# A change to a kernel

A Trainium2 kernel in raw Bass. Each change is traced through the code before it is run; then its result is given, and at the end why.

## The kernel

This version passes the check below. Parts that the changes do not touch are left out, as marked.

~~~python
from contextlib import ExitStack
import numpy as np
import concourse.bass as bass
from concourse import mybir
ALU = mybir.AluOpType
ACT = mybir.ActivationFunctionType
AX = mybir.AxisListType
F32 = mybir.dt.float32
BF16 = mybir.dt.bfloat16
P = 128
B = 4
S = 256
QT = S // P
D = 128
L = 1601
HA, DA = 2, 64
HX, DX = 16, 8
HF = 512
FJ = HF // P
EPS = 1e-5
UB = 4
KT_FULL = L // P
LAST = L - KT_FULL * P
KT = KT_FULL + 1
UNITS = B * UB
GU = 2 * KT
EB = 3
PB = 13
KC = 4
CW = (L + 3) // KC
LP = KC * CW
MU = 4 * QT * KC
NR = 4
K_PART = (0, 1, 2, 0, 1, 0)
Q_PART = (0, 0, 0, 1, 1, 2)
TERMS = len(K_PART)
RUNS = ((0, 3), (3, 5), (5, 6))
TR = TERMS * DX
MR = 3
KR = MR + TR
HALF = P // 2
VW = DX + 1
VQ = 4 * VW
TWO_ONES = np.array([0x3F803F80], np.uint32).view(np.float32)[0]
VT = UB * VQ
VPAD = KT * VT + 32 - VW
W_COLS, C_COLS = {}, {}
def _columns(table, items):
    at = 0
    for name, width in items:
        table[name] = (at, at + width)
        at += width
    return at
W_N = _columns(W_COLS, [("Wk", D), ("bq", 1), ("bk", 1), ("bv", 1), ("bo", D), ("wq", D), ("wqs", D), ("wk", D), ("wks", D),
                        ("wv", D), ("wo", D), ("Wq", D), ("Wv", D),
                        ("Wo", D), ("W1", HF), ("W2", FJ * D), ("b1", FJ), ("b2", D), ("scale", 1)])
C_N = _columns(C_COLS, [("ident", P), ("pow", 2 * B), ("eps", QT), ("zero", 1),
                        ("cos", 2 * S), ("sin", 2 * S), ("mask", 3 * P),
                        ("select", 16), ("blocks", 4), ("pick", 3 * P), ("ones", L), ("zeros", S)])
W_FIRST = W_COLS["Wv"][1]
C_FIRST = C_COLS["zero"][1]
C_HELD = C_COLS["pick"][1]
def constants():
    c = np.zeros((P, C_N), np.float32)
    def put(name, v):
        a, b = C_COLS[name]
        c[:v.shape[0], a:b] = v.reshape(v.shape[0], b - a)
    put("ident", np.eye(P, dtype=np.float32))
    theta = np.exp(np.log(np.float32(10000.0)) * np.arange(DA // 2, dtype=np.float32) / np.float32(DA))
    angle = np.arange(S, dtype=np.float32)[None, :] * theta.astype(np.float32)[:, None]
    row = np.arange(P)
    scale = np.float32(DA ** -0.25)
    cos = np.cos(angle)[(row % DA) // 2] * scale
    sin = np.sin(angle)[(row % DA) // 2] * scale * np.where(row % 2, 1.0, -1.0)[:, None]
    put("cos", np.concatenate([cos, cos], 1).astype(np.float32))
    put("sin", np.concatenate([sin, sin], 1).astype(np.float32))
    causal = np.where(np.tril(np.ones((P, P), bool)), 0.0, -1e30).astype(np.float32)
    put("mask", np.concatenate([causal, np.zeros((P, P), np.float32), causal], 1))
    put("pow", np.full((P, 2 * B), -0.5, np.float32))
    put("eps", np.full((P, QT), EPS, np.float32))
    select = np.zeros((P, 4, 4), np.float32)
    for g, first in enumerate((1, 2, 9, 10)):
        for i in range(4):
            select[first + 2 * i, g, i] = 1.0
    put("select", select)
    put("blocks", np.eye(4, dtype=np.float32))
    pick = np.zeros((P, 2, 3, P), np.uint16)
    for hp in range(2):
        for par in range(2):
            for t, part in enumerate(Q_PART):
                for d in range(DX):
                    pick[2 * DX * par + 2 * d + hp, hp, part, HALF * par + MR + DX * t + d] = 0x3F80
    put("pick", pick.view(np.float32))
    put("ones", np.full((MR, L), TWO_ONES, np.float32))
    return c
SIDE = {
    (3, 0): [("ctx", 3)],
    (3, 1): [("prep", "ln1", 2)], (3, 4): [("prep", "xT", 2)], (3, 7): [("prep", "qk", 2)], (3, 9): [("prep", "qks", 2)],
    (0, 1): [("prep", "e0", 1), ("prep", "e1", 1)], (0, 4): [("prep", "soft", 1)], (0, 5): [("prep", "v", 1)],
    (0, 6): [("prep", "pn", 1)], (0, 7): [("post", "OT", -1)], (0, 9): [("post", "Wo", -1), ("prep", "K0", 2)], (0, 10): [("prep", "pT0", 1), ("prep", "pT1", 1)], (0, 11): [("prep", "K1", 2)],
    (0, 12): [("prep", "av", 1)],
    (1, 0): [("prep", "K2", 2)], (1, 1): [("prep", "wo", 1), ("post", "x3T", -1)], (1, 3): [("prep", "K3", 2)],
    (1, 4): [("prep", "store0", 2)], (1, 6): [("prep", "x2T", 1)],
    (1, 8): [("prep", "q", 1), ("prep", "store1", 2)], (1, 9): [("prep", "split", 1)],
    (1, 11): [("post", "low", -1)],
    (2, 0): [("prep", "V0", 2)], (2, 3): [("prep", "V1", 2)], (2, 6): [("prep", "V2", 2)], (2, 8): [("prep", "V3", 2)],
    (2, 9): [("prep", "load", 1)],
}
SIDE_LAST = {
    (0, 7): [("post", "OT", -1)], (0, 9): [("post", "Wo", -1)], (1, 0): [("post", "x3T", -1)], (1, 3): [("post", "low", -1)],
    (3, 5): [("post", "h0", -1)], (3, 8): [("post", "h1", -1)],
}
HIDDEN_AT = (11, 3)
HIDDEN = (("post", "h0", 0), "M", "M", ("post", "h1", 0), "M", "M", "PV", "M", "M", ("post", "h0", 1), "M", "M", "PV",
          ("post", "h1", 1), "M", "M", "PV")
OUT_AT = {(11, 8): ("post", "out", 0), (11, 11): ("post", "out", 1)}
FIRST = [("keep", 20), ("ln1", 0), ("ln1", 1), ("xT", 0), ("qk", 0), ("qks", 0), ("K0", 0), ("K1", 0), ("keep", 5),
         ("e0", 0), ("e1", 0), ("soft", 0), ("pn", 0), ("K2", 0), ("K3", 0), ("store0", 0), ("v", 0), ("xT", 1), ("keep", 6),
         ("qk", 1), ("pT0", 0), ("pT1", 0), ("av", 0), ("store1", 0), ("wo", 0), ("U0", 0), ("U1", 0), ("U2", 0), ("U3", 0),
         ("keep", 3), ("ln2", 0), ("x2T", 0), ("q", 0), ("split", 0), ("qks", 1), ("keep", 3), ("pick", 0),
         ("U4", 0), ("U5", 0), ("U6", 0), ("load", 0), ("keep", 2)]
BETWEEN = (("K0",), ("K1",), ("K2",), ("K3", "store0"), ("V0",), ("V1",), ("V2",), ("V3", "store1"))
TAIL = (("post", "G0", 2), ("post", "OT", 3), ("post", "G1", 2), ("post", "Wo", 3), ("post", "out", 2), ("keep", 4),
        ("post", "ln3", 3), ("post", "x3T", 3), ("post", "low0", 3), ("post", "low1", 3), ("post", "low2", 3),
        ("post", "g0", 3), ("post", "g1", 3), ("post", "g2", 3), ("post", "g3", 3), ("post", "last", 3))
AHEAD = (14, 13, 7, 10)
AHEAD_AT = {1: 6, 13: 18, 14: 14, 15: 10}
COUNT = ((2, 1, 2, 2, 2, 2, 2, 2, 2, 2, 3, 2, 2), (3, 3, 2, 3, 2, 3, 3, 3, 3, 2, 2, 3, 3),
         (3, 3, 3, 3, 3, 3, 3, 3, 2, 2, 3, 2, 3), (3, 2, 2, 3, 3, 3, 2, 2, 3, 2, 2, 2, 2))
COUNT_AT = {0: (3, 2, 3, 3, 2, 3, 3, 3, 2, 2, 2, 2, 3), 11: (2, 2, 2, 12, 2, 2, 2, 2, 2, 2, 2, 2, 2),
            12: (2, 2, 2, 3, 2, 2, 2, 2, 2, 2, 3, 2, 2), 13: (2, 2, 3, 2, 2, 2, 2, 3, 2, 2, 2, 2, 2),
            14: (3, 3, 2, 3, 2, 3, 2, 2, 2, 0, 0, 0, 0), 15: (0,) * KT}
TURN_AT = (11, 11, 11, 10)
def ahead(v):
    return AHEAD_AT.get(v, AHEAD[v % UB])
def max_head(k):
    return 1 - k % 2
def sums_due(v, t):
    g, h = KT * v + t, KT * HIDDEN_AT[0] + HIDDEN_AT[1]
    due = range(g - 3, g) if g == h else () if g in (h + 1, h + 2) else range(g - 3, g - 2)
    return [("PV", *divmod(i, KT)) for i in due if i >= 0]
def unit_plan(v):
    b, u = divmod(v, UB)
    count = COUNT_AT.get(v, COUNT[u])
    todo = [("M", v + 1, k) for k in range(ahead(v + 1), MU) if v + 1 < UNITS]
    todo += [("M", v + 2, k) for k in range(ahead(v + 2)) if v + 2 < UNITS]
    assert len(todo) == sum(count), (v, len(todo), sum(count))
    plan = []
    for t in range(KT):
        now, todo = todo[:count[t]], todo[count[t]:]
        first = 1 - max_head(now[0][2]) if now else 0
        for n, par in enumerate((first, 1 - first)):
            plan.append(("S", v, t, n, 0, par))
            plan += now[:1]
            now = now[1:]
            plan.append(("S", v, t, n, 1, par))
        sums = sums_due(v, t)
        if (v, t) == HIDDEN_AT:
            for what in HIDDEN:
                plan.append(now.pop(0) if what == "M" else sums.pop(0) if what == "PV" else what)
        plan += now
        if t == 4 and v:
            plan.append(("norm", v - 1))
        if t == TURN_AT[u] and v + 1 < UNITS:
            plan.append(("mT", v + 1))
        for *what, off in (SIDE if b < B - 1 else SIDE_LAST).get((u, t), []):
            if 0 <= b + off < B:
                plan.append((*what, b + off))
        if (v, t) in OUT_AT:
            plan.append(OUT_AT[v, t])
        plan += sums
    assert not todo
    return plan
def start_plan():
    plan = [what if what[0] == "keep" else ("prep", *what) for what in FIRST]
    for i in range(MU // 4):
        plan += [("M", 0, k) for k in range(4 * i, 4 * i + 4)] + [("prep", name, 1) for name in BETWEEN[i]]
    plan += [("ctx", 2)]
    return plan + [("M", 1, k) for k in range(4)] + [("keep", 3), ("mT", 0)] + [("M", 1, k) for k in range(4, ahead(1))] + [("keep", 2)]
def end_plan():
    return [("PV", UNITS - 1, t) for t in range(KT - 3, KT)] + [("norm", UNITS - 1), *TAIL]
START_PLAN = start_plan()
END_PLAN = end_plan()
PLAN = START_PLAN + [item for v in range(UNITS) for item in unit_plan(v)] + END_PLAN
ORDER = {item[1:3] + item[5:]: item[3] for item in PLAN if item[0] == "S"}
NO_SLOT = ("ln1", "ln2", "ln3", "soft", "store0", "store1", "split", "pn", "low", "load", "G0", "G1", "last")
def ring_slots():
    slots, used, held, at = {}, [0] * NR, [], 0
    for item in PLAN:
        if item in BANKS or item[0] not in ("M", "mT", "norm", "prep", "post") or item[1] in NO_SLOT:
            continue
        if item == ("post", "out", 2):
            held = []
        while at % NR in held:
            at += 1
        slots[item] = at % NR, used[at % NR]
        if item in (("post", "h0", 2), ("post", "h1", 2)):
            held.append(at % NR)
        used[at % NR] += 1
        at += 1
    return slots
def score_banks():
    banks = {}
    for item in PLAN:
        if item[0] == "S" and item[4] == 0:
            banks[item[:4]] = len(banks)
        elif item in HIDDEN:
            banks[item] = len(banks)
    return banks
BANKS = score_banks()
RING = ring_slots()
def last_values(b):
    return ("prep", "V3" if b else "U6", b)
def value_tiles(name):
    width = 4 if name[0] == "V" else 2
    t0 = width * int(name[1])
# ... lines 217 to 219 left out
def decoder_kernel(nc, x, ctx_t, weights, consts, out):
    k_rows = nc.dram_tensor("k_rows", (B, TERMS, D, L), BF16, kind="Internal").ap()
    ffn_rows = nc.dram_tensor("ffn_rows", (B, 16, D), F32, kind="Internal").ap()
    q_rows = nc.dram_tensor("q_rows", (B, TERMS, D, S), BF16, kind="Internal").ap()
    with ExitStack() as ctx:
        def sb(name, shape, dt=F32):
            return ctx.enter_context(nc.sbuf_tensor(name, shape, dt))
        def sem(name):
            return ctx.enter_context(nc.semaphore(name))
        w_sb = sb("w_sb", [P, W_N])
        c_sb = sb("c_sb", [P, C_HELD])
        def W(name):
            return w_sb[:, W_COLS[name][0]:W_COLS[name][1]]
        def C(name, rows=P):
            return c_sb[0:rows, C_COLS[name][0]:C_COLS[name][1]]
# ... lines 235 to 237 left out
        x_all = sb("x_all", [P, B, QT, D])
# ... lines 239 to 275 left out
        v_aug = sb("v_aug", [P, 3, VPAD])
        k_unit = sb("k_unit", [P, UB, 2 * L], BF16)
        q_unit = sb("q_unit", [P, UB, 2, S], BF16)
        probs = sb("probs", [P, PB, 2 * S])
        part_max = sb("part_max", [P, 2, QT, 2, 2, KC])
        neg_max = sb("neg_max", [P, 2, QT * 4])
        max_rest = sb("max_rest", [P, QT * 4])
        max_parts = sb("max_parts", [P, QT * 4, 3], BF16)
# ... lines 284 to 298 left out
        y_out = sb("y_out", [P, 2, QT, D])
        ring = [ctx.enter_context(nc.psum_tensor(f"ring{i}", [P, 512], F32)) for i in range(NR)]
        score = [ctx.enter_context(nc.psum_tensor(f"score{i}", [P, 512], F32)) for i in range(EB)]
        wsum = ctx.enter_context(nc.psum_tensor("wsum", [P, 512], F32))
        weights_in = sem("weights_in")
        out_weights_in = sem("out_weights_in")
        consts_in = sem("consts_in")
        tables_in = sem("tables_in")
        x_in = sem("x_in")
        pads_set = sem("pads_set")
        ones_in = sem("ones_in")
        ident_set = sem("ident_set")
        still_set = sem("still_set")
        bq_set = sem("bq_set")
        filled = [sem(f"filled{i}") for i in range(NR)]
        drained = [sem(f"drained{i}") for i in range(NR)]
# ... lines 315 to 317 left out
        rstd1_set = sem("rstd1_set")
# ... lines 319 to 350 left out
        y_free = sem("y_free")
        unit_max_done = sem("unit_max_done")
        max_split = sem("max_split")
# ... lines 354 to 358 left out
        block = ctx.enter_context(nc.Block())
        @block.sync
        def _(sp):
            sp.dma_start(x_all[:, :, :, :].rearrange("p b q d -> p (b q) d"),
                         x.rearrange("b (q p) d -> p (b q) d", p=P)).then_inc(x_in, 16)
            sp.dma_start(c_sb[:, 0:C_FIRST], consts[:, 0:C_FIRST]).then_inc(consts_in, 16)
            sp.dma_start(w_sb[:, 0:W_FIRST], weights[:, 0:W_FIRST]).then_inc(weights_in, 16)
            sp.dma_start(ctx_sb[:, 0, 0:L], ctx_t[0, :, :]).then_inc(ctx_in[0], 16)
            sp.dma_start(c_sb[:, C_FIRST:C_HELD], consts[:, C_FIRST:C_HELD]).then_inc(tables_in, 16)
            sp.dma_start(ctx_sb[:, 1, 0:L], ctx_t[1, :, :]).then_inc(ctx_in[1], 16)
            for par in range(2):
                ones = consts[0:MR, C_COLS["ones"][0]:C_COLS["ones"][1]]
# ... lines 371 to 465 left out
        def _(pool):
            g = nc.gpsimd
            g.memset(ctx_sb[:, :, L:LP], 0.0)
            g.memset(v_aug[:, :, :].rearrange("p b n -> p (b n)"), 1.0).then_inc(pads_set, 1)
            g.memset(y_out[:, :, :, :], 0.0).then_inc(y_free, 16)
            pool.wait_ge(consts_in, 16)
            for i, (t0, t1) in enumerate(((0, QT), (QT, B * QT))):
                pool.wait_ge(mv1_set, t1)
                g.tensor_scalar(var1[:, t0:t1], mv1[:, :, :, 1].rearrange("p b q -> p (b q)")[:, t0:t1], EPS, None, ALU.add)\
                    .then_inc(var1_set, 1)
                pool.wait_ge(var1_set, i + 1)
                g.tensor_tensor(rstd1[:, :, :].rearrange("p b q -> p (b q)")[:, t0:t1], var1[:, t0:t1],
                                C("pow")[:, t0:t1], ALU.pow).then_inc(rstd1_set, 1)
            pool.wait_ge(weights_in, 16)
            g.tensor_scalar(bq_scaled[:, :], W("bq"), DX ** -0.5, None, ALU.mult).then_inc(bq_set, 1)
            def first_part(to, src):
                return g.tensor_tensor(to, src, C("zero").to_broadcast([P, src.shape[1]]), ALU.add)
            for item in PLAN:
                kind = item[0]
                if kind == "M" and item[2] == MU - 1 and item[1]:
                    v = item[1]
                    pool.wait_ge(unit_max_done, v + 1)
                    s, n = RING["mT", v - 1]
                    pool.wait_ge(drained[s], n + 1)
                    first_part(max_parts[:, :, 0], neg_max[:, v % 2, :]).then_inc(max_split, 1)
                    pool.wait_ge(max_split, 4 * v + 1)
                    g.tensor_tensor(max_rest[:, :], neg_max[:, v % 2, :], max_parts[:, :, 0], ALU.subtract)\
# ... lines 493 to 497 left out
                        .then_inc(max_split, 1)
                elif kind == "prep":
                    name, b = item[1:]
                    if name == "ln1" and b:
                        s, n = RING["prep", "xT", b - 1]
                        pool.wait_ge(filled[s], n + 1)
                        pool.wait_ge(rstd1_set, 2)
                        for q in range(QT):
                            last = g.tensor_scalar(xn1[:, q, :], x_all[:, b, q, :], mv1[:, b, q, 0:1],
                                                   rstd1[:, b, q:q + 1], ALU.subtract, ALU.mult)
                        last.then_inc(xn1_done, 1)
                    elif name == "K1" or name == "K3" and b:
                        h = int(name[1]) // 2
                        cols = slice(2 * CW * h, 2 * CW * (h + 1))
                        s, n = RING[item]
                        pool.wait_ge(drained[s], n + 1)
                        if b == 1:
                            pool.wait_ge(first_keys_written, 32 * len(RUNS))
# ... lines 516 to 598 left out
        def _(dve):
            v_ = nc.vector
            v_.memset(still[:, :], 0.0).then_inc(still_set, 1)
            dve.wait_ge(x_in, 16)
            for tiles in (range(QT), range(QT, B * QT)):
                for i in tiles:
                    v_.bn_stats(stats1[:, i, :], x_all[:, i // QT, i % QT, :]).then_inc(stats1_set, 1)
                for i in tiles:
                    dve.wait_ge(stats1_set, i + 1)
                    v_.bn_aggr(mv1[:, i // QT, i % QT, :], stats1[:, i, :]).then_inc(mv1_set, 1)
            dve.wait_ge(consts_in, 16)
            v_.tensor_copy(ident_bf[:, :], C("ident")).then_inc(ident_set, 1)
            def take(item):
                s, n = RING[item]
                dve.wait_ge(filled[s], n + 1)
                return s, n
            def wait_drained(item):
                s, n = RING[item]
                dve.wait_ge(drained[s], n + 1)
            def maximum(item):
                v, k = item[1:]
                par = v % 2
                hp, q, c, head = k // (2 * QT * KC), k // (2 * KC) % QT, k // 2 % KC, max_head(k)
                s, n = take(item)
                v_.tensor_reduce(part_max[:, par, q, head, hp, c:c + 1], ring[s][:, 0:CW], AX.X, ALU.max)\
                    .then_inc(drained[s], 1)
                if k == MU - 1:
                    dve.wait_ge(drained[s], n + 1)
                    v_.tensor_reduce(neg_max[:, par, :],
                                     part_max[:, par, :, :, :, :].rearrange("p q a h c -> p (q a h) c"),
                                     AX.X, ALU.max, negate=True).then_inc(unit_max_done, 1)
                    if v == 0:
                        zero = C("zero").to_broadcast([P, 4 * QT])
                        dve.wait_ge(unit_max_done, 1)
                        v_.tensor_tensor(max_parts[:, :, 0], neg_max[:, 0, :], zero, ALU.add).then_inc(max_split, 1)
                        dve.wait_ge(max_split, 1)
                        v_.tensor_tensor(max_rest[:, :], neg_max[:, 0, :], max_parts[:, :, 0], ALU.subtract)\
                            .then_inc(max_split, 1)
                        dve.wait_ge(max_split, 2)
                        v_.tensor_tensor(max_parts[:, :, 1], max_rest[:, :], zero, ALU.add).then_inc(max_split, 1)
                        dve.wait_ge(max_split, 3)
                        v_.tensor_tensor(max_parts[:, :, 2], max_rest[:, :], max_parts[:, :, 1], ALU.subtract)\
                            .then_inc(max_split, 1)
            def norm(item):
                b, u = divmod(item[1], UB)
                s, n = take(item)
                got = ring[s][:, 0:S].rearrange("p (q j c) -> p q j c", q=QT, j=4)
                v_.reciprocal(unit_rsum[:, u % 2, :, :], got[:, :, :, DX]).then_inc(unit_rsum_done, 1)
                dve.wait_ge(unit_rsum_done, item[1] + 1)
                for q in range(QT):
                    last = v_.tensor_tensor(
                        x_ctx[:, q, 4 * DX * u:4 * DX * (u + 1)].rearrange("p (j c) -> p j c", j=4),
                        got[:, q, :, 0:DX], unit_rsum[:, u % 2, q, :].unsqueeze(2).to_broadcast([P, 4, DX]), ALU.mult)
                last.then_inc(drained[s], 1)
            def prep(item):
                name, nb = item[1:]
                if name == "ln1" and nb == 0:
                    dve.wait_ge(rstd1_set, 1)
                    for q in range(QT):
                        last = v_.tensor_scalar(xn1[:, q, :], x_all[:, nb, q, :], mv1[:, nb, q, 0:1],
# ... lines 659 to 674 left out
                    v_.tensor_tensor(energy[:, h, :], ring[s][:, 0:3 * P], C("mask"), ALU.add)\
# ... lines 676 to 679 left out
                        v_.tensor_reduce(neg_rowmax[:, 0, :], energy[:, :, 0:P], AX.X, ALU.max, negate=True)
                        v_.tensor_reduce(neg_rowmax[:, 1, :], energy[:, :, P:3 * P], AX.X, ALU.max, negate=True)\
                            .then_inc(rowmax_done, 1)
                elif name == "K3" and nb == 0:
                    cols = slice(2 * CW, 4 * CW)
                    wait_drained(item)
                    v_.tensor_copy(k_parts[:, 0, cols], k_full[:, cols]).then_inc(k_split[1], 1)
                    dve.wait_ge(k_split[1], 1)
                    v_.tensor_tensor(k_rest[:, cols], k_full[:, cols], k_parts[:, 0, cols], ALU.subtract)\
# ... lines 689 to 801 left out
            def take(item):
                s, n = RING[item]
                act.wait_ge(filled[s], n + 1)
                return s, n
# ... lines 806 to 823 left out
            def prep(item):
                name, nb = item[1:]
                if name in ("xT", "av", "x2T"):
                    s, n = take(item)
                    to = {"xT": xn1_t, "av": attn_out_t, "x2T": xn2_t}[name]
                    a_.activation(to[:, :], ring[s][:, 0:S], ACT.Copy).then_inc(drained[s], 1)
                elif name == "v":
                    s, n = take(item)
                    a_.activation(v_self[:, :, :].rearrange("p q d -> p (q d)"), ring[s][:, 0:S], ACT.Copy)\
                        .then_inc(drained[s], 1)
                elif name == "soft":
                    act.wait_ge(rowmax_done, nb + 1)
                    for q in range(QT):
                        cols = slice(0, P) if q == 0 else slice(P, 3 * P)
                        for h in range(HA):
                            last = a_.activation(prob_self[:, h, cols], energy[:, h, cols], ACT.Exp,
                                                 bias=neg_rowmax[:, q, h:h + 1], accum_out=prob_sum[:, q, h:h + 1])
                    last.then_inc(soft_done, 1)
                elif name in ("pT0", "pT1"):
                    s, n = take(item)
                    a_.activation(prob_self_t[:, int(name[2]), :], ring[s][:, 0:3 * P], ACT.Copy)\
                        .then_inc(drained[s], 1)
                elif name in ("K0", "K1", "K2", "K3"):
                    c = int(name[1])
                    if nb:
                        act.wait_ge(k_split[c // 2], 4 * nb)
                    s, n = take(item)
                    a_.activation(k_full[:, CW * c:CW * (c + 1)], ring[s][:, 0:CW], ACT.Identity, bias=W("bk"))\
                        .then_inc(drained[s], 1)
                elif name[0] in "UV":
                    if name[1] == "0":
                        act.wait_ge(pads_set, 1)
                        if nb > 2:
                            act.wait_ge(pv_done, KT * UB * (nb - 2))
                    t0, tn, short = value_tiles(name)
                    s, n = take(item)
                    if tn:
                        last = a_.activation(v_aug[:, nb % 3, VT * t0:VT * (t0 + tn)]
                                             .rearrange("p (n c) -> p n c", c=VW)[:, :, 0:DX],
                                             ring[s][:, 0:D * tn].rearrange("p (n c) -> p n c", c=DX), ACT.Copy)
                    if short:
                        last = a_.activation(v_aug[0:LAST, nb % 3, VT * KT_FULL:VT * KT]
                                             .rearrange("p (n c) -> p n c", c=VW)[:, :, 0:DX],
                                             ring[s][0:LAST, D * tn:D * (tn + 1)]
                                             .rearrange("p (n c) -> p n c", c=DX), ACT.Copy)
                    last.then_inc(drained[s], 1)
                elif name == "pick":
                    s, n = take(item)
                    a_.activation(q_unit[:, 0, :, :].rearrange("p h n -> p (h n)"), ring[s][:, :], ACT.Copy)\
                        .then_inc(drained[s], 1)
                elif name == "q":
                    act.wait_ge(bq_set, 1)
                    s, n = take(item)
                    a_.activation(q_full[:, :], ring[s][:, 0:S], ACT.Identity, bias=bq_scaled[:, :],
                                  scale=DX ** -0.5).then_inc(drained[s], 1)
# ... lines 879 to 916 left out
        def _(pe):
            mm, turn = nc.tensor.matmul, nc.tensor.transpose
            def keep(n):
                for _ in range(n):
                    mm(score[0][:, :], still[:, 0:P], still[:, :], start=True, stop=True)
            def strips(to, lhs_t, rhs, start=True, stop=True):
                for at in range(0, lhs_t.shape[1], 32):
                    end = min(at + 32, lhs_t.shape[1])
                    last = mm(to[at:end, :], lhs_t[:, at:end], rhs, start=start, stop=stop)
                return last
            def take(item, after=()):
                s, n = RING[item]
                for name in after:
                    slot, m = RING[item[0], name, item[2]]
                    if slot != s:
                        pe.wait_ge(drained[slot], m + 1)
                if n:
                    pe.wait_ge(drained[s], n)
                return s
# ... lines 936 to 965 left out
            def maximum(item):
                v, k = item[1:]
                u = v % UB
                hp, q, c, head = k // (2 * QT * KC), k // (2 * KC) % QT, k // 2 % KC, max_head(k)
                if k == 0:
                    pe.wait_ge(unit_in[u], 96 * (v // UB + 1) - (64 if u == 0 else 0))
                    if v == 0:
                        s, n = RING["prep", "pick", 0]
                        pe.wait_ge(drained[s], n + 1)
                    if v < UB:
                        pe.wait_ge(ones_in, 32)
                s = take(item)
                rows = slice(HALF * head, HALF * head + KR)
                mm(ring[s][:, 0:CW], q_unit[rows, u, hp, P * q:P * (q + 1)],
                   k_unit[rows, u, L * hp + (CW - 1) * c:L * hp + (CW - 1) * c + CW], start=True, stop=True)\
                    .then_inc(filled[s], 1)
            def turn_max(item):
                pe.wait_ge(max_split, 4 * (item[1] + 1))
                s = take(item)
                for par in range(2):
                    for hp in range(2):
                        for q in range(QT):
                            at = S * hp + P * q
                            last = turn(ring[s][HALF * par:HALF * par + MR, :].bitcast(BF16)[:, at:at + P],
                                        max_parts[:, 4 * q + 2 * par + hp, :], ident_bf[:, :])
                last.then_inc(filled[s], 1)
            def norm(item):
                pe.wait_ge(unit_ctx_done, item[1] + 1)
                s = take(item)
                for q in range(QT):
                    last = turn(ring[s][:, P * q:P * (q + 1)], unit_ctx[:, P * q:P * (q + 1)], C("ident"))
                last.then_inc(filled[s], 1)
            def turn_tokens(item, src, after=()):
                s = take(item, after)
                for q in range(QT):
                    last = turn(ring[s][:, P * q:P * (q + 1)], src[:, q, :], C("ident"))
                last.then_inc(filled[s], 1)
            def prep(item):
                name, nb = item[1:]
                if name == "xT":
                    pe.wait_ge(xn1_done, nb + 1)
                    turn_tokens(item, xn1)
                elif name in ("qk", "qks"):
                    s = take(item, ("xT",))
                    for i, w in enumerate(("wq", "wk") if name == "qk" else ("wqs", "wks")):
                        last = strips(ring[s][:, S * i:S * (i + 1)], W(w), xn1_t[:, :])
                    last.then_inc(filled[s], 1)
# ... lines 1013 to 1015 left out
                        last = strips(ring[s][:, P * q:P * (q + 1)], xn1_t[:, P * q:P * (q + 1)], W("wv"))
# ... lines 1017 to 1046 left out
                        last = strips(ring[s][:, D * q:D * (q + 1)], attn_out_t[:, P * q:P * (q + 1)], W("wo"))
# ... lines 1048 to 1053 left out
                    strips(ring[s][:, 0:S], W("Wq"), xn2_t[:, :]).then_inc(filled[s], 1)
                elif name in ("K0", "K1", "K2", "K3"):
                    pe.wait_ge(ctx_in[nb % 2], 16 * (nb // 2 + 1))
                    pe.wait_ge(pads_set, 1)
                    s = take(item)
                    at = CW * int(name[1])
                    strips(ring[s][:, 0:CW], W("Wk"), ctx_sb[:, nb % 2, at:at + CW]).then_inc(filled[s], 1)
                elif name == "pick":
                    pe.wait_ge(q_split, 4)
                    pe.wait_ge(tables_in, 16)
                    s = take(item)
                    pick = C("pick").bitcast(BF16).rearrange("p (h t r) -> p h t r", h=2, t=3)
                    for hp in range(2):
# ... lines 1067 to 1078 left out
            def post(item):
# ... lines 1080 to 1083 left out
                    turn_tokens(item, x_ctx)
                elif name == "Wo":
                    pe.wait_ge(out_weights_in, 16)
                    pe.wait_ge(tables_in, 16)
                    s = take(item, ("OT",))
                    for q in range(QT):
                        last = strips(ring[s][:, D * q:D * (q + 1)], x_ctx_t[:, P * q:P * (q + 1)], W("Wo"))
# ... lines 1091 to 1147 left out
            pe.wait_ge(still_set, 1)
            keep(PLAN[0][1])
            pe.wait_ge(consts_in, 16)
            pe.wait_ge(weights_in, 16)
            pe.wait_ge(ident_set, 1)
            for item in PLAN[1:]:
                if item[0] == "S":
# ... lines 1155 to 1169 left out
def kernel(**inputs):
# ... lines 1171 to 1175 left out
    wq, wk = a["L0_attn_wq"], a["L0_attn_wk"]
# ... lines 1177 to 1194 left out
    args = [nc.dram_tensor(name, v.shape, mybir.dt.from_np(v.dtype), kind="ExternalInput").ap()
            for name, v in arrays.items()]
    out = nc.dram_tensor("out", (B, S, D), F32, kind="ExternalOutput").ap()
# ... lines 1198 to 1201 left out
~~~

## The check

Each version is built for the chip and then run in the instruction-level simulator with its race detector on. The run must end, and the outputs must be finite and agree with the reference within bounds. A version can fail by a data race, a semaphore race, a deadlock, NaN or inf, wrong values, a read of memory that it has not written, or a refusal by the build. The simulator fills memory that was never written with NaN and refuses most reads of bytes that still belong to an earlier tile. The race detector takes semaphore waits and drains, with what follows from them, as order. Queue order serves between TensorE's matmuls and transposes, except in the row-tile case below; on another engine it does not order a compute instruction's write after an earlier compute instruction's read, whatever the distance. It also counts as data races, when nothing orders them, two engines on one PSUM bank and 32-partition quadrant, reads included; two matmuls from different row tiles of one tiling mode into one bank and quadrant; and two Pool instructions in which different Q7 cores both read or both write the same 16 partitions, the cores being counted from each operand's start partition. A wait on an engine's compute instruction covers its earlier compute instructions. Most reads of SBUF or PSUM bytes last written under another tensor's name are refused, padding included.

## Change 1, to the kernel above

~~~diff
--- before.py
+++ after.py
@@ -29,7 +29,10 @@
 KC = 4
 CW = (L + 3) // KC
 LP = KC * CW
-MU = 4 * QT * KC
+MW = 512
+MC = L // MW
+MREST = L - MC * MW
+MU = 4 * QT * MC + 2
 NR = 4
 K_PART = (0, 1, 2, 0, 1, 0)
 Q_PART = (0, 0, 0, 1, 1, 2)
@@ -51,14 +54,16 @@
         table[name] = (at, at + width)
         at += width
     return at
-W_N = _columns(W_COLS, [("Wk", D), ("bq", 1), ("bk", 1), ("bv", 1), ("bo", D), ("wq", D), ("wqs", D), ("wk", D), ("wks", D),
-                        ("wv", D), ("wo", D), ("Wq", D), ("Wv", D),
+W_N = _columns(W_COLS, [("wq", D), ("wqs", D), ("wk", D), ("wks", D),
+                        ("Wk", D), ("bq", 1), ("bk", 1), ("bv", 1), ("bo", D), ("wv", D), ("wo", D), ("Wq", D), ("Wv", D),
                         ("Wo", D), ("W1", HF), ("W2", FJ * D), ("b1", FJ), ("b2", D), ("scale", 1)])
 C_N = _columns(C_COLS, [("ident", P), ("pow", 2 * B), ("eps", QT), ("zero", 1),
                         ("cos", 2 * S), ("sin", 2 * S), ("mask", 3 * P),
                         ("select", 16), ("blocks", 4), ("pick", 3 * P), ("ones", L), ("zeros", S)])
+W_TURN = W_COLS["wks"][1]
 W_FIRST = W_COLS["Wv"][1]
 C_FIRST = C_COLS["zero"][1]
+C_TURN = C_COLS["mask"][1]
 C_HELD = C_COLS["pick"][1]
 def constants():
     c = np.zeros((P, C_N), np.float32)
@@ -97,9 +102,9 @@
     (3, 0): [("ctx", 3)],
     (3, 1): [("prep", "ln1", 2)], (3, 4): [("prep", "xT", 2)], (3, 7): [("prep", "qk", 2)], (3, 9): [("prep", "qks", 2)],
     (0, 1): [("prep", "e0", 1), ("prep", "e1", 1)], (0, 4): [("prep", "soft", 1)], (0, 5): [("prep", "v", 1)],
-    (0, 6): [("prep", "pn", 1)], (0, 7): [("post", "OT", -1)], (0, 9): [("post", "Wo", -1), ("prep", "K0", 2)], (0, 10): [("prep", "pT0", 1), ("prep", "pT1", 1)], (0, 11): [("prep", "K1", 2)],
+    (0, 6): [("prep", "pn", 1)], (0, 7): [("post", "OT", -1)], (0, 9): [("post", "Wo", -1), ("prep", "K0", 2)], (0, 10): [("prep", "pT0", 1), ("prep", "pT1", 1)], (0, 11): [("prep", "K1", 2), ("prep", "parts0", 2)],
     (0, 12): [("prep", "av", 1)],
-    (1, 0): [("prep", "K2", 2)], (1, 1): [("prep", "wo", 1), ("post", "x3T", -1)], (1, 3): [("prep", "K3", 2)],
+    (1, 0): [("prep", "K2", 2)], (1, 1): [("prep", "wo", 1), ("post", "x3T", -1)], (1, 3): [("prep", "K3", 2), ("prep", "parts1", 2)],
     (1, 4): [("prep", "store0", 2)], (1, 6): [("prep", "x2T", 1)],
     (1, 8): [("prep", "q", 1), ("prep", "store1", 2)], (1, 9): [("prep", "split", 1)],
     (1, 11): [("post", "low", -1)],
@@ -108,33 +113,37 @@
 }
 SIDE_LAST = {
     (0, 7): [("post", "OT", -1)], (0, 9): [("post", "Wo", -1)], (1, 0): [("post", "x3T", -1)], (1, 3): [("post", "low", -1)],
-    (3, 5): [("post", "h0", -1)], (3, 8): [("post", "h1", -1)],
+    (2, 9): [("post", "h0", -1)], (2, 12): [("post", "h1", -1)],
 }
 HIDDEN_AT = (11, 3)
-HIDDEN = (("post", "h0", 0), "M", "M", ("post", "h1", 0), "M", "M", "PV", "M", "M", ("post", "h0", 1), "M", "M", "PV",
-          ("post", "h1", 1), "M", "M", "PV")
+HIDDEN = (("post", "h0", 0), "M", "M", ("post", "h1", 0), ("post", "h0", 1), "M", "PV", "M", ("post", "h1", 1), "PV", "M",
+          "M", "PV")
 OUT_AT = {(11, 8): ("post", "out", 0), (11, 11): ("post", "out", 1)}
-FIRST = [("keep", 20), ("ln1", 0), ("ln1", 1), ("xT", 0), ("qk", 0), ("qks", 0), ("K0", 0), ("K1", 0), ("keep", 5),
-         ("e0", 0), ("e1", 0), ("soft", 0), ("pn", 0), ("K2", 0), ("K3", 0), ("store0", 0), ("v", 0), ("xT", 1), ("keep", 6),
-         ("qk", 1), ("pT0", 0), ("pT1", 0), ("av", 0), ("store1", 0), ("wo", 0), ("U0", 0), ("U1", 0), ("U2", 0), ("U3", 0),
-         ("keep", 3), ("ln2", 0), ("x2T", 0), ("q", 0), ("split", 0), ("qks", 1), ("keep", 3), ("pick", 0),
-         ("U4", 0), ("U5", 0), ("U6", 0), ("load", 0), ("keep", 2)]
-BETWEEN = (("K0",), ("K1",), ("K2",), ("K3", "store0"), ("V0",), ("V1",), ("V2",), ("V3", "store1"))
-TAIL = (("post", "G0", 2), ("post", "OT", 3), ("post", "G1", 2), ("post", "Wo", 3), ("post", "out", 2), ("keep", 4),
-        ("post", "ln3", 3), ("post", "x3T", 3), ("post", "low0", 3), ("post", "low1", 3), ("post", "low2", 3),
-        ("post", "g0", 3), ("post", "g1", 3), ("post", "g2", 3), ("post", "g3", 3), ("post", "last", 3))
-AHEAD = (14, 13, 7, 10)
-AHEAD_AT = {1: 6, 13: 18, 14: 14, 15: 10}
-COUNT = ((2, 1, 2, 2, 2, 2, 2, 2, 2, 2, 3, 2, 2), (3, 3, 2, 3, 2, 3, 3, 3, 3, 2, 2, 3, 3),
-         (3, 3, 3, 3, 3, 3, 3, 3, 2, 2, 3, 2, 3), (3, 2, 2, 3, 3, 3, 2, 2, 3, 2, 2, 2, 2))
-COUNT_AT = {0: (3, 2, 3, 3, 2, 3, 3, 3, 2, 2, 2, 2, 3), 11: (2, 2, 2, 12, 2, 2, 2, 2, 2, 2, 2, 2, 2),
-            12: (2, 2, 2, 3, 2, 2, 2, 2, 2, 2, 3, 2, 2), 13: (2, 2, 3, 2, 2, 2, 2, 3, 2, 2, 2, 2, 2),
-            14: (3, 3, 2, 3, 2, 3, 2, 2, 2, 0, 0, 0, 0), 15: (0,) * KT}
+FIRST = [("keep", 14), ("ln1", 0), ("xT", 0), ("qk", 0), ("qks", 0), ("stats", 1), ("ln1", 1), ("keep", 2), ("e0", 0), ("e1", 0),
+         ("stats", 2), ("K0", 0), ("K1", 0), ("parts0", 0), ("soft", 0), ("K2", 0), ("K3", 0), ("v", 0), ("xT", 1), ("keep", 6),
+         ("pn", 0), ("pT0", 0), ("pT1", 0), ("parts1", 0), ("store0", 0), ("store1", 0), ("U0", 0), ("av", 0), ("keep", 2),
+         ("wo", 0), ("qk", 1), ("qks", 1), ("U1", 0), ("keep", 5), ("ln2", 0), ("x2T", 0), ("q", 0), ("split", 0), ("U2", 0),
+         ("U3", 0), ("U4", 0), ("keep", 2), ("pick", 0), ("load", 0), ("keep", 3)]
+BETWEEN = ((("U5", 0),), (("K0", 1),), (("K1", 1), ("parts0", 1)), (("K2", 1),), (("K3", 1), ("store0", 1)),
+           (("V0", 1), ("U6", 0)), (("V1", 1),), (("V2", 1), ("V3", 1)))
+TAIL = (("keep", 2), ("norm", UNITS - 1), ("keep", 2), ("post", "G0", 2), ("post", "OT", 3), ("keep", 4), ("post", "G1", 2),
+        ("post", "Wo", 3), ("post", "out", 2), ("keep", 4), ("post", "ln3", 3), ("post", "x3T", 3), ("post", "low0", 3),
+        ("post", "low1", 3), ("post", "low2", 3), ("post", "g0", 3), ("post", "g1", 3), ("post", "g2", 3), ("post", "g3", 3),
+        ("post", "last", 3))
+AHEAD = (11, 11, 6, 8)
+AHEAD_AT = {1: 6, 13: 17, 14: 11, 15: 8}
+COUNT = ((2, 1, 2, 2, 1, 2, 2, 1, 2, 1, 2, 1, 2), (2, 2, 2, 2, 2, 2, 2, 2, 3, 2, 2, 2, 3),
+         (3, 2, 2, 2, 2, 2, 3, 2, 2, 2, 2, 2, 3), (2, 2, 2, 2, 2, 2, 2, 2, 2, 2, 2, 2, 2))
+COUNT_AT = {0: (2, 2, 2, 2, 2, 2, 2, 2, 2, 2, 2, 2, 2), 11: (2, 2, 2, 8, 4, 3, 2, 2, 2, 2, 1, 1, 1),
+            12: (2, 2, 2, 2, 1, 2, 1, 2, 1, 2, 1, 1, 1), 13: (2, 2, 2, 2, 2, 2, 2, 2, 2, 2, 1, 1, 1),
+            14: (3, 2, 2, 2, 2, 2, 2, 2, 1, 0, 0, 0, 0), 15: (0,) * KT}
 TURN_AT = (11, 11, 11, 10)
 def ahead(v):
     return AHEAD_AT.get(v, AHEAD[v % UB])
 def max_head(k):
     return 1 - k % 2
+def max_place(k):
+    return k // (2 * QT * MC), k // (2 * MC) % QT, k // 2 % MC if k < MU - 2 else MC, max_head(k)
 def sums_due(v, t):
     g, h = KT * v + t, KT * HIDDEN_AT[0] + HIDDEN_AT[1]
     due = range(g - 3, g) if g == h else () if g in (h + 1, h + 2) else range(g - 3, g - 2)
@@ -173,17 +182,18 @@
     return plan
 def start_plan():
     plan = [what if what[0] == "keep" else ("prep", *what) for what in FIRST]
-    for i in range(MU // 4):
-        plan += [("M", 0, k) for k in range(4 * i, 4 * i + 4)] + [("prep", name, 1) for name in BETWEEN[i]]
-    plan += [("ctx", 2)]
-    return plan + [("M", 1, k) for k in range(4)] + [("keep", 3), ("mT", 0)] + [("M", 1, k) for k in range(4, ahead(1))] + [("keep", 2)]
+    for i, sides in enumerate(BETWEEN):
+        plan += [("M", 0, k) for k in range(3 * i, 3 * i + 3)] + [("prep", *what) for what in sides]
+    plan += [("M", 0, k) for k in range(3 * len(BETWEEN), MU)] + [("ctx", 2)]
+    plan += [("M", 1, k) for k in range(4)] + [("keep", 5), ("mT", 0)] + [("M", 1, k) for k in range(4, ahead(1))]
+    return plan + [("prep", "parts1", 1), ("prep", "store1", 1), ("keep", 2)]
 def end_plan():
-    return [("PV", UNITS - 1, t) for t in range(KT - 3, KT)] + [("norm", UNITS - 1), *TAIL]
+    return [("PV", UNITS - 1, t) for t in range(KT - 3, KT)] + list(TAIL)
 START_PLAN = start_plan()
 END_PLAN = end_plan()
 PLAN = START_PLAN + [item for v in range(UNITS) for item in unit_plan(v)] + END_PLAN
 ORDER = {item[1:3] + item[5:]: item[3] for item in PLAN if item[0] == "S"}
-NO_SLOT = ("ln1", "ln2", "ln3", "soft", "store0", "store1", "split", "pn", "low", "load", "G0", "G1", "last")
+NO_SLOT = ("ln1", "ln2", "ln3", "soft", "store0", "store1", "split", "pn", "parts0", "parts1", "stats", "low", "load", "G0", "G1", "last")
 def ring_slots():
     slots, used, held, at = {}, [0] * NR, [], 0
     for item in PLAN:
@@ -277,7 +287,7 @@
         k_unit = sb("k_unit", [P, UB, 2 * L], BF16)
         q_unit = sb("q_unit", [P, UB, 2, S], BF16)
         probs = sb("probs", [P, PB, 2 * S])
-        part_max = sb("part_max", [P, 2, QT, 2, 2, KC])
+        part_max = sb("part_max", [P, 2, QT, 2, 2, MC + 1])
         neg_max = sb("neg_max", [P, 2, QT * 4])
         max_rest = sb("max_rest", [P, QT * 4])
         max_parts = sb("max_parts", [P, QT * 4, 3], BF16)
@@ -304,7 +314,9 @@
         out_weights_in = sem("out_weights_in")
         consts_in = sem("consts_in")
         tables_in = sem("tables_in")
-        x_in = sem("x_in")
+        turn_weights_in = sem("turn_weights_in")
+        pick_in = sem("pick_in")
+        x_in = [sem("x_in0"), sem("x_in1")]
         pads_set = sem("pads_set")
         ones_in = sem("ones_in")
         ident_set = sem("ident_set")
@@ -359,12 +371,15 @@
         block = ctx.enter_context(nc.Block())
         @block.sync
         def _(sp):
-            sp.dma_start(x_all[:, :, :, :].rearrange("p b q d -> p (b q) d"),
-                         x.rearrange("b (q p) d -> p (b q) d", p=P)).then_inc(x_in, 16)
+            sp.dma_start(x_all[:, 0, :, :], x[0, :, :].rearrange("(q p) d -> p q d", p=P)).then_inc(x_in[0], 16)
             sp.dma_start(c_sb[:, 0:C_FIRST], consts[:, 0:C_FIRST]).then_inc(consts_in, 16)
-            sp.dma_start(w_sb[:, 0:W_FIRST], weights[:, 0:W_FIRST]).then_inc(weights_in, 16)
+            sp.dma_start(w_sb[:, 0:W_TURN], weights[:, 0:W_TURN]).then_inc(turn_weights_in, 16)
+            sp.dma_start(x_all[:, 1:B, :, :].rearrange("p b q d -> p (b q) d"),
+                         x[1:B, :, :].rearrange("b (q p) d -> p (b q) d", p=P)).then_inc(x_in[1], 16)
+            sp.dma_start(c_sb[:, C_FIRST:C_TURN], consts[:, C_FIRST:C_TURN]).then_inc(tables_in, 16)
+            sp.dma_start(w_sb[:, W_TURN:W_FIRST], weights[:, W_TURN:W_FIRST]).then_inc(weights_in, 16)
             sp.dma_start(ctx_sb[:, 0, 0:L], ctx_t[0, :, :]).then_inc(ctx_in[0], 16)
-            sp.dma_start(c_sb[:, C_FIRST:C_HELD], consts[:, C_FIRST:C_HELD]).then_inc(tables_in, 16)
+            sp.dma_start(c_sb[:, C_TURN:C_HELD], consts[:, C_TURN:C_HELD]).then_inc(pick_in, 16)
             sp.dma_start(ctx_sb[:, 1, 0:L], ctx_t[1, :, :]).then_inc(ctx_in[1], 16)
             for par in range(2):
                 ones = consts[0:MR, C_COLS["ones"][0]:C_COLS["ones"][1]]
@@ -466,27 +481,30 @@
         def _(pool):
             g = nc.gpsimd
             g.memset(ctx_sb[:, :, L:LP], 0.0)
-            g.memset(v_aug[:, :, :].rearrange("p b n -> p (b n)"), 1.0).then_inc(pads_set, 1)
-            g.memset(y_out[:, :, :, :], 0.0).then_inc(y_free, 16)
+            g.memset(v_aug[:, :, 0:KT * VT].rearrange("p b (n c) -> p b n c", c=VW)[:, :, :, DX], 1.0)
+            g.memset(v_aug[:, :, KT * VT:VPAD], 0.0).then_inc(pads_set, 1)
             pool.wait_ge(consts_in, 16)
-            for i, (t0, t1) in enumerate(((0, QT), (QT, B * QT))):
+            def first_norms(i, t0, t1):
                 pool.wait_ge(mv1_set, t1)
                 g.tensor_scalar(var1[:, t0:t1], mv1[:, :, :, 1].rearrange("p b q -> p (b q)")[:, t0:t1], EPS, None, ALU.add)\
                     .then_inc(var1_set, 1)
                 pool.wait_ge(var1_set, i + 1)
                 g.tensor_tensor(rstd1[:, :, :].rearrange("p b q -> p (b q)")[:, t0:t1], var1[:, t0:t1],
                                 C("pow")[:, t0:t1], ALU.pow).then_inc(rstd1_set, 1)
+            first_norms(0, 0, QT)
+            g.memset(y_out[:, :, :, :], 0.0).then_inc(y_free, 16)
             pool.wait_ge(weights_in, 16)
             g.tensor_scalar(bq_scaled[:, :], W("bq"), DX ** -0.5, None, ALU.mult).then_inc(bq_set, 1)
             def first_part(to, src):
                 return g.tensor_tensor(to, src, C("zero").to_broadcast([P, src.shape[1]]), ALU.add)
             for item in PLAN:
                 kind = item[0]
-                if kind == "M" and item[2] == MU - 1 and item[1]:
+                if kind == "M" and item[2] == MU - 1:
                     v = item[1]
                     pool.wait_ge(unit_max_done, v + 1)
-                    s, n = RING["mT", v - 1]
-                    pool.wait_ge(drained[s], n + 1)
+                    if v:
+                        s, n = RING["mT", v - 1]
+                        pool.wait_ge(drained[s], n + 1)
                     first_part(max_parts[:, :, 0], neg_max[:, v % 2, :]).then_inc(max_split, 1)
                     pool.wait_ge(max_split, 4 * v + 1)
                     g.tensor_tensor(max_rest[:, :], neg_max[:, v % 2, :], max_parts[:, :, 0], ALU.subtract)\
@@ -498,18 +516,20 @@
                         .then_inc(max_split, 1)
                 elif kind == "prep":
                     name, b = item[1:]
-                    if name == "ln1" and b:
+                    if name == "stats":
+                        first_norms(b, QT if b == 1 else 2 * QT, 2 * QT if b == 1 else B * QT)
+                    elif name == "ln1" and b:
                         s, n = RING["prep", "xT", b - 1]
                         pool.wait_ge(filled[s], n + 1)
-                        pool.wait_ge(rstd1_set, 2)
+                        pool.wait_ge(rstd1_set, min(b, 2) + 1)
                         for q in range(QT):
                             last = g.tensor_scalar(xn1[:, q, :], x_all[:, b, q, :], mv1[:, b, q, 0:1],
                                                    rstd1[:, b, q:q + 1], ALU.subtract, ALU.mult)
                         last.then_inc(xn1_done, 1)
-                    elif name == "K1" or name == "K3" and b:
-                        h = int(name[1]) // 2
+                    elif name == "parts0" or name == "parts1" and b:
+                        h = int(name[5])
                         cols = slice(2 * CW * h, 2 * CW * (h + 1))
-                        s, n = RING[item]
+                        s, n = RING["prep", "K1" if h == 0 else "K3", b]
                         pool.wait_ge(drained[s], n + 1)
                         if b == 1:
                             pool.wait_ge(first_keys_written, 32 * len(RUNS))
@@ -599,13 +619,14 @@
         def _(dve):
             v_ = nc.vector
             v_.memset(still[:, :], 0.0).then_inc(still_set, 1)
-            dve.wait_ge(x_in, 16)
-            for tiles in (range(QT), range(QT, B * QT)):
+            def first_norms(tiles):
                 for i in tiles:
                     v_.bn_stats(stats1[:, i, :], x_all[:, i // QT, i % QT, :]).then_inc(stats1_set, 1)
                 for i in tiles:
                     dve.wait_ge(stats1_set, i + 1)
                     v_.bn_aggr(mv1[:, i // QT, i % QT, :], stats1[:, i, :]).then_inc(mv1_set, 1)
+            dve.wait_ge(x_in[0], 16)
+            first_norms(range(QT))
             dve.wait_ge(consts_in, 16)
             v_.tensor_copy(ident_bf[:, :], C("ident")).then_inc(ident_set, 1)
             def take(item):
@@ -618,27 +639,20 @@
             def maximum(item):
                 v, k = item[1:]
                 par = v % 2
-                hp, q, c, head = k // (2 * QT * KC), k // (2 * KC) % QT, k // 2 % KC, max_head(k)
+                hp, q, c, head = max_place(k)
                 s, n = take(item)
-                v_.tensor_reduce(part_max[:, par, q, head, hp, c:c + 1], ring[s][:, 0:CW], AX.X, ALU.max)\
-                    .then_inc(drained[s], 1)
+                if c < MC:
+                    v_.tensor_reduce(part_max[:, par, q, head, hp, c:c + 1], ring[s][:, 0:MW], AX.X, ALU.max)\
+                        .then_inc(drained[s], 1)
+                else:
+                    v_.tensor_reduce(part_max[:, par, :, head, :, MC],
+                                     ring[s][:, 0:2 * QT * MREST].rearrange("p (q h c) -> p q h c", q=QT, h=2),
+                                     AX.X, ALU.max).then_inc(drained[s], 1)
                 if k == MU - 1:
                     dve.wait_ge(drained[s], n + 1)
                     v_.tensor_reduce(neg_max[:, par, :],
                                      part_max[:, par, :, :, :, :].rearrange("p q a h c -> p (q a h) c"),
                                      AX.X, ALU.max, negate=True).then_inc(unit_max_done, 1)
-                    if v == 0:
-                        zero = C("zero").to_broadcast([P, 4 * QT])
-                        dve.wait_ge(unit_max_done, 1)
-                        v_.tensor_tensor(max_parts[:, :, 0], neg_max[:, 0, :], zero, ALU.add).then_inc(max_split, 1)
-                        dve.wait_ge(max_split, 1)
-                        v_.tensor_tensor(max_rest[:, :], neg_max[:, 0, :], max_parts[:, :, 0], ALU.subtract)\
-                            .then_inc(max_split, 1)
-                        dve.wait_ge(max_split, 2)
-                        v_.tensor_tensor(max_parts[:, :, 1], max_rest[:, :], zero, ALU.add).then_inc(max_split, 1)
-                        dve.wait_ge(max_split, 3)
-                        v_.tensor_tensor(max_parts[:, :, 2], max_rest[:, :], max_parts[:, :, 1], ALU.subtract)\
-                            .then_inc(max_split, 1)
             def norm(item):
                 b, u = divmod(item[1], UB)
                 s, n = take(item)
@@ -652,7 +666,10 @@
                 last.then_inc(drained[s], 1)
             def prep(item):
                 name, nb = item[1:]
-                if name == "ln1" and nb == 0:
+                if name == "stats":
+                    dve.wait_ge(x_in[1], 16)
+                    first_norms(range(QT, 2 * QT) if nb == 1 else range(2 * QT, B * QT))
+                elif name == "ln1" and nb == 0:
                     dve.wait_ge(rstd1_set, 1)
                     for q in range(QT):
                         last = v_.tensor_scalar(xn1[:, q, :], x_all[:, nb, q, :], mv1[:, nb, q, 0:1],
@@ -680,9 +697,9 @@
                         v_.tensor_reduce(neg_rowmax[:, 0, :], energy[:, :, 0:P], AX.X, ALU.max, negate=True)
                         v_.tensor_reduce(neg_rowmax[:, 1, :], energy[:, :, P:3 * P], AX.X, ALU.max, negate=True)\
                             .then_inc(rowmax_done, 1)
-                elif name == "K3" and nb == 0:
+                elif name == "parts1" and nb == 0:
                     cols = slice(2 * CW, 4 * CW)
-                    wait_drained(item)
+                    wait_drained(("prep", "K3", nb))
                     v_.tensor_copy(k_parts[:, 0, cols], k_full[:, cols]).then_inc(k_split[1], 1)
                     dve.wait_ge(k_split[1], 1)
                     v_.tensor_tensor(k_rest[:, cols], k_full[:, cols], k_parts[:, 0, cols], ALU.subtract)\
@@ -966,7 +983,7 @@
             def maximum(item):
                 v, k = item[1:]
                 u = v % UB
-                hp, q, c, head = k // (2 * QT * KC), k // (2 * KC) % QT, k // 2 % KC, max_head(k)
+                hp, q, c, head = max_place(k)
                 if k == 0:
                     pe.wait_ge(unit_in[u], 96 * (v // UB + 1) - (64 if u == 0 else 0))
                     if v == 0:
@@ -976,9 +993,16 @@
                         pe.wait_ge(ones_in, 32)
                 s = take(item)
                 rows = slice(HALF * head, HALF * head + KR)
-                mm(ring[s][:, 0:CW], q_unit[rows, u, hp, P * q:P * (q + 1)],
-                   k_unit[rows, u, L * hp + (CW - 1) * c:L * hp + (CW - 1) * c + CW], start=True, stop=True)\
-                    .then_inc(filled[s], 1)
+                if c < MC:
+                    mm(ring[s][:, 0:MW], q_unit[rows, u, hp, P * q:P * (q + 1)],
+                       k_unit[rows, u, L * hp + MW * c:L * hp + MW * (c + 1)], start=True, stop=True).then_inc(filled[s], 1)
+                else:
+                    for q in range(QT):
+                        for hp in range(2):
+                            at = MREST * (2 * q + hp)
+                            last = mm(ring[s][:, at:at + MREST], q_unit[rows, u, hp, P * q:P * (q + 1)],
+                                      k_unit[rows, u, L * hp + MW * MC:L * (hp + 1)], start=True, stop=True)
+                    last.then_inc(filled[s], 1)
             def turn_max(item):
                 pe.wait_ge(max_split, 4 * (item[1] + 1))
                 s = take(item)
@@ -1006,6 +1030,7 @@
                     pe.wait_ge(xn1_done, nb + 1)
                     turn_tokens(item, xn1)
                 elif name in ("qk", "qks"):
+                    pe.wait_ge(turn_weights_in, 16)
                     s = take(item, ("xT",))
                     for i, w in enumerate(("wq", "wk") if name == "qk" else ("wqs", "wks")):
                         last = strips(ring[s][:, S * i:S * (i + 1)], W(w), xn1_t[:, :])
@@ -1054,13 +1079,14 @@
                     strips(ring[s][:, 0:S], W("Wq"), xn2_t[:, :]).then_inc(filled[s], 1)
                 elif name in ("K0", "K1", "K2", "K3"):
                     pe.wait_ge(ctx_in[nb % 2], 16 * (nb // 2 + 1))
+                    pe.wait_ge(weights_in, 16)
                     pe.wait_ge(pads_set, 1)
                     s = take(item)
                     at = CW * int(name[1])
                     strips(ring[s][:, 0:CW], W("Wk"), ctx_sb[:, nb % 2, at:at + CW]).then_inc(filled[s], 1)
                 elif name == "pick":
                     pe.wait_ge(q_split, 4)
-                    pe.wait_ge(tables_in, 16)
+                    pe.wait_ge(pick_in, 16)
                     s = take(item)
                     pick = C("pick").bitcast(BF16).rearrange("p (h t r) -> p h t r", h=2, t=3)
                     for hp in range(2):
@@ -1084,7 +1110,6 @@
                     turn_tokens(item, x_ctx)
                 elif name == "Wo":
                     pe.wait_ge(out_weights_in, 16)
-                    pe.wait_ge(tables_in, 16)
                     s = take(item, ("OT",))
                     for q in range(QT):
                         last = strips(ring[s][:, D * q:D * (q + 1)], x_ctx_t[:, P * q:P * (q + 1)], W("Wo"))
@@ -1148,7 +1173,6 @@
             pe.wait_ge(still_set, 1)
             keep(PLAN[0][1])
             pe.wait_ge(consts_in, 16)
-            pe.wait_ge(weights_in, 16)
             pe.wait_ge(ident_set, 1)
             for item in PLAN[1:]:
                 if item[0] == "S":
~~~

### Trace

1. The hunks, in order.
 - Constants: MW=512, MC=1601//512=3, MREST=65, MU=4*2*3+2=26 (was 32).
 - Weight columns are reordered with wq, wqs, wk, wks first; new bounds W_TURN=512 and C_TURN (end of mask).
 - SIDE, SIDE_LAST, HIDDEN, FIRST, BETWEEN, TAIL, AHEAD and COUNT are rewritten; new items "stats", "parts0", "parts1" join NO_SLOT.
 - `part_max` ends in MC+1=4 columns, as before (KC=4).
 - Semaphores: `x_in` becomes two; `turn_weights_in` and `pick_in` are new.
 - SP: x, weights and consts are split into more DMAs.
 - Pool: `v_aug` pads are two memsets; rstd comes in three groups; `y_out` memset moves; the v=0 max split moves from Vector to Pool.
 - Vector: statistics in three groups; maximum has a remainder branch.
 - PE: maximum has a remainder branch; waits move.

2. Counts. The assertion in `unit_plan` is `len(todo) == sum(count)`, with todo = 26-ahead(v+1)+ahead(v+2).
 - v=0: ahead(1)=6, ahead(2)=6: 20+6=26; COUNT_AT[0] sums to 26.
 - v=1: 20+ahead(3)=8: 28; COUNT[1]: 2*13+1+1=28.
 - v=2: 18+ahead(4)=11: 29; COUNT[2]: 26+3=29.
 - v=3: 15+11=26; 26.
 - v=4: ahead(5)=11, ahead(6)=6: 15+6=21; COUNT[0]: 2+1+2+2+1+2+2+1+2+1+2+1+2=21.
 - v=11: ahead(12)=11, ahead(13)=17: 15+17=32; 2+2+2+8+4+3+2+2+2+2+1+1+1=32.
 - v=12: 9+11=20; 2+2+2+2+1+2+1+2+1+2+1+1+1=20.
 - v=13: 15+8=23; 20+3=23.
 - v=14: 18; 3+14+1=18 (3, seven 2s, 1).
 - v=10: ahead(11)=8, ahead(12)=11: 18+11=29; v=9: 20+8=28; v=15: 0.
 All agree.

3. HIDDEN at (11,3): the scan takes `now` of 8, the S loop uses two, six remain. HIDDEN now has M's: M, M, M, M, M, M, counted as 2 + 1 + 1 + 2 = 6. PV's: three, equal to range(g-3, g). No pop is from an empty list.

4. `max_place`. k=0: hp 0, q 0, c 0, head 1. k=5: c=5//2%3=2. k=6: q=6//6%2=1. k=12: hp=1. k=23: hp 1, q 1, c 2, head 0. k=24: c=MC, head 1; k=25: head 0. In the remainder branch hp=2 and q=0 are computed but not used on either engine, because PE rebinds q and hp in loops and Vector slices. All 2*2*2*3 full chunks and 2 remainders are covered, so each `part_max` element is written each unit.

5. Is the remainder matmul right? `at = MREST*(2*q+hp)`: 0, 65, 130, 195, ending at 260 ≤ 512. Keys are L*hp+1536 to L*(hp+1), 65 wide. Vector reads `[:, 0:260]` as (q h c), reducing to [P,2,2], and writes `part_max[:, par, :, head, :, MC]`, dims (q, hp). The order matches. Four start=True matmuls share a bank; each clears bits but not data (the Trainium skill's PSUM page), and columns are disjoint, so nothing is lost. All have the same row tile (64*head, KR=51 rows), so no row-tile conflict exists within a bank. Successive M's use different ring slots. `take` waits for the slot's drain.

6. Ordering inside a unit: neg_max reads `part_max` after `dve.wait_ge(drained[s], n + 1)` for the last M. That wait covers earlier Vector instructions. Items of unit v+2 can be issued in the tail of unit v, after unit v+1's M's, with par differing; `part_max` of v is rewritten by v+2, whose first M follows the last M of v+1 and its wait on `drained`, later than the neg_max of v. Is the reduce of neg_max for v ordered before the rewrite? The wait at v+1's k=25 covers it. This closes.

7. Max split for v=0 moves to Pool: `if kind == "M" and item[2] == MU - 1`. Pool waits `unit_max_done>=1`, then `first_part`, then `max_split` 1 to 4. The printed count is 4*v+1 onwards, so v=0 ends at 4 and `turn_max` waits 4. `C("zero")` is covered by Pool's consts wait. For v=1 the drained wait on mT 0 remains. neg_max of v=2 overwrites that of v=0 after M's of v=2 end; a Pool read of neg_max 0 precedes mT 0, which v=1's split awaits. Does Vector's write for v=2 wait for Pool's read? M(2,25) is issued after mT(1) or near; PE program order: mT 0 waits max_split 4 before M(1,4) onward; Vector's take of those is later. So it closes for v=0; for later v, mT(v+1) at TURN_AT 11 (10 for u=3) comes before M(v+2,25), as M(v+2) reaches only ahead() there. This closes.

8. Pool deadlock? In start_plan the M(0,25) on Pool is a new blocking point: M(0,24),(0,25) come after BETWEEN's eight groups (24 M's). Earlier Pool items are K parts for b=1: "parts0",1 waits `first_keys_written >= 32*len(RUNS)`, SP or other stores of b=0, and drained K1. Those depend on store0 0 and store1 0, placed in FIRST before. "parts1",1 comes after mT 0 and M(1,..). On Pool, parts1,1 follows the split 0. ACT K's for b=2 wait k_split 4*nb, far later. V0 to V3 of b=1 have no wait on parts. store1,1 follows parts1,1. No cycle is visible among these.

9. K0 to K3 for nb=1 on ACT: `k_split[c//2] >= 4*nb` needs k_split[1]>=4 from parts1,0 for K2/K3 and k_split[0]>=4 from parts0,0 for K0/K1. Vector does parts1,0 for b=0; Pool skips it by `name == "parts1" and b`. Vector waits K3,0 drained. parts1 0 precedes store0 and store1 in FIRST. Fine. For parts0,0 Pool waits K1 drained; that covers K0 since ACT increments K1 later and a wait covers earlier instructions.

10. Statistics. Vector's FIRST order: tiles 0 to 1 before PLAN, then ln1,0, then "qk"... then ("stats",1), ("ln1",1) and ("stats",2). Pool `first_norms(1, 2, 4)` waits `mv1_set>=4`, `var1_set>=2`; (2, 4, 8) waits 8 and 3. ln1,b waits rstd1_set min(b,2)+1: b=1 gives 2, b=2 and 3 give 3. Vector's `bn_stats` reads x_all batch 1 on, waiting x_in[1]. Pool reads x_all for b≥1 after stats; the mv1 wait chain carries x_in[1]. Vector stats1_set wait `i+1` counts 1 to 8. Does Vector in ln1,0 wait rstd1_set 1? Pool sends it before the `y_out` memset and weights wait, so it arrives. Other readers of x_all (residual adds) lie in left-out lines; they follow ln1 in data flow.

11. Pool's ln1,1 waits filled of xT 0, PE. Pool's "stats",1 needs Vector's bn_aggr, which follows Vector's qk,0/qks,0 work, which needs PE qk 0, needing turn_weights_in and xT drained. PE order: xT 0, qk 0, qks 0, e0... No cycle.
 Pool reaching PLAN needs `weights_in`, an SP DMA with no wait before. Closed.

12. Tables: cos and sin are used at qk 0 by Vector (and perhaps Pool), mask at e0; `tables_in` covers C_FIRST:C_TURN, which includes cos, sin and mask. "select" and "blocks" lie after C_TURN, under `pick_in`. Who reads them? No printed line does. Previously PE waited `tables_in` at pick and at "Wo". Now PE waits `pick_in` at pick,0 before any scores and all posts, so any PE reads of select/blocks there would be ordered. Vector and ACT use of select is not visible. `C_HELD` columns are all loaded.

13. Weights: turn weights wq..wks columns 0:512 under `turn_weights_in`; qk and qks wait it. The rest, Wk, bq, bk, bv, bo, wv, wo, Wq, Wv, are under `weights_in`. PE waits it at K0 (before v, wo, q, U): FIRST has K0,0 before those. ACT's K bias `W("bk")` follows filled of K, carried from PE's wait. Pool's bq waits it. Are e0/e1 before K0 in need of weights? They use rotated q and k products, not W, in left-out lines. wq, wqs, wk and wks widths sum to 4*128=512=W_TURN. W_FIRST unchanged in total.

14. `v_aug` pads. Width KT*VT: KT=13, UB=4, VQ=36, VW=9 (DX=8), VT=144; 13*144=1872; VPAD=1872+32-9=1895. Previously everything was 1.0. Now the ones columns (c=8) of all tiles are set and the tail 1872:1895 is 0.0. The value columns 0..7 are written by U/V: full tiles on all partitions, and the short tile on rows `0:LAST` only, LAST=1601-1536=65. So rows 65 to 127 of the last tile's value columns are now never written. Does PV read them? The product for t=12 in left-out `products` could use rows 0:LAST or all 128; the key count is 65 and probs rows beyond 65 would hold another tile's stale exponentials unless masked. A full-partition contraction would count those stale keys as ones in both the numerator and the ones column, so the passing version must restrict rows to LAST or zero probs there. `zeros` in consts is for S columns, and is used in left-out lines.

15. Does the lhs or moving window read past the unit's 9 columns? VPAD's 32-VW tail indicates a 32-wide window from each (t,u,j) start: 9 columns needed plus 23 following. The window for the start of tile t reaches into the next columns, tiles of following units or the next tile, and the last one into the tail. For t=11 on rows 0:128, start 144*11+135=1719 spans to 1751: columns 1728 to 1751 belong to tile 12, on all 128 partitions. There rows 65 to 127 value columns were 1.0 from the old memset; now nothing writes them in any of the three buffers.

16. Would that read fail? The simulator fills unwritten memory with NaN and the check fails on a read of unwritten memory. The window width is in the left-out `products`, but `VPAD = KT * VT + 32 - VW` shows padding of exactly 23, which is meaningful only if reads start at each VW group and are 32 wide. The last group starts at 1863, and 1863+32=1895=VPAD. So the groups at t=11 whose start exceeds 1728-32=1696 read columns of tile 12: starts 1701, 1710, 1719. Rows 65 to 127 of tile 12 at value columns would be NaN.

17. Can those be written otherwise? U6/V3 tile writers are `v_aug[0:LAST, ...]` with `short`; full tiles `VT*t0:VT*(t0+tn)` stop at KT_FULL=12 tiles. `value_tiles` is partly left out, but V3 has t0=12, tn=0 and U6 t0=12, so tile 12 is short. No other printed line writes `v_aug`. Another ordering issue: earlier tiles' windows overrun into the next tile of the same unit, whose values may not be written yet, but all of V precedes PV by waits. Only the rows 65 to 127 hole remains.

18. Remaining checks. The strided memset has dims [P,3,52,4... ]: (n c) with c=9 gives n=208, a legal 3-D pattern; adjacent tail memset is disjoint in columns. Its increment is on the last one; a wait covers the earlier ones. Removing ctx pads is not involved. TAIL's norm moved behind keeps: `keep` writes score[0], still read possibly by ACT exp; after the last PV all exps are consumed. SIDE_LAST h0/h1 of post -1 (b=2) are at (2,9) and (2,12), after low at (1,3).

19. Weighing. Counts, slots, semaphores and the remainder maxima close. The one open fault is the `v_aug` hole: the memset no longer covers rows 65 to 127 of the last tile's value columns, and the padding of 32-VW points to 32-wide reads from tile 11 on all 128 rows that enter it. The reading line itself is left out, so the finding rests on VPAD. The forecast is a read of never-written memory, first met at PV of unit 0 at t=11.

Verdict before the run: it reads memory that it has not written, or goes out of bounds (chance of passing: 23 in 100).

### Result

The version read memory that it had not written, or went out of bounds.

~~~text
RuntimeError: Attempt to read data for sbuf tensor v_aug (id: 49) accessed memory that's partially uninitialized
~~~

## Trying a fix

Steps 14 to 17 found this fault: the message's partially uninitialized `v_aug` matches the hole at rows 65 to 127 in the last tile's value columns, 1728 up to 1872. The repair must fill them before `pads_set`. Filling from partition 0 keeps every Q7 core on its usual partitions.

~~~diff
--- before.py
+++ after.py
@@ -482,6 +482,6 @@
             g = nc.gpsimd
             g.memset(ctx_sb[:, :, L:LP], 0.0)
-            g.memset(v_aug[:, :, 0:KT * VT].rearrange("p b (n c) -> p b n c", c=VW)[:, :, :, DX], 1.0)
-            g.memset(v_aug[:, :, KT * VT:VPAD], 0.0).then_inc(pads_set, 1)
+            g.memset(v_aug[:, :, 0:KT_FULL * VT].rearrange("p b (n c) -> p b n c", c=VW)[:, :, :, DX], 1.0)
+            g.memset(v_aug[:, :, KT_FULL * VT:VPAD], 1.0).then_inc(pads_set, 1)
             pool.wait_ge(consts_in, 16)
             def first_norms(i, t0, t1):
~~~

The second memset now covers columns 1728 up to 1895 in all three buffers on all 128 partitions, with the 1.0 of the passing version. The first stops at 1728, so the two share no byte. Scalar already waits on `pads_set` before writing values. No count or space total changes. The remaining risk is a second fault behind the first, likely in left-out readers of the split tables or in the new item order; it weighs less than the repair. Chance of passing: 77 in 100.

The patched version passed the check.

The run confirms that with tile 12 filled on every row the check finds no unwritten read and no later fault; the patched version was not run on a chip. The patch cures the fault and adds no wait. It gives up part of the narrowing: tile 12 is filled whole again, and the tail returns from 0.0 to 1.0, a change that no run tested alone. It does not show which instruction read the hole.

## Why change 1 failed

The rule comes from the check: most reads need bytes that were written before. Before the change, the single `g.memset(v_aug[:, :, :]..., 1.0)` met it for every row and column, so the copies limited to `0:LAST` left no hole. The lines that read `v_aug` are not printed, so besides the window from tile 11, a full-row read of tile 12 itself stays possible.

On a chip those bytes would be stale. The printed `norm` uses only columns 0 to 8 of each 32, which points to little harm under the window reading; whether harm follows is not settled and not run.

The trace in hindsight. The decisive work is steps 14 to 17: the narrowed memset, the `short` copy limited to 65 rows, and the overrun from tile 11.

Step 19 is false in "first met at PV of unit 0 at t=11". By step 16's own starts, 1701, 1710 and 1719 lie 117, 126 and 135 columns into the tile; with VQ = 36 they belong to u = 3, while unit 0's last window there ends at 1584 + 27 + 32 = 1643, below 1728. On the window reading the first reader is unit 3. Step 17's "the next tile of the same unit" is also false: by the layout, a window that leaves a tile starts in u = 3 and enters the u = 0 columns of the next tile. Step 18's "[P,3,52,4... ]" should be [P, 3, 208], as its own n=208 shows; neither slip touches the verdict.

Steps 14 and 16 rest on left-out lines: the row limits at t=12 and the window width, though `got` supports the latter by splitting 256 columns into 2 x 4 x 32. Step 17's V-before-PV waits and step 12's table readers also rest on unseen lines. The failing run's message names only `v_aug`. The patched version leaves the value columns of tiles 0 to 11 unfilled as change 1 did, and passes, so the two runs together settle that the hole in tile 12 is what was read. That pass also shows that the check meets no second fault behind it.

To carry over. When a whole-buffer memset is narrowed to the columns thought necessary, list for the partial last tile which rows each remaining write covers, and check padded reads from the neighbouring tile against those rows.
